# A change to a kernel

A Trainium2 kernel in Tile for eight cores. Each change is traced through the code before it is run; then its result is given, and at the end why.

## The inputs

From the reference program:

~~~python
kernel_name = 'mk_flamingo_gated_d1_seqx_r4_7b8cae'
~~~

The reference program's inputs, by name, type and shape, before any split over the cores:

~~~text
x: bfloat16 [4, 512, 512]
ctx_1024: bfloat16 [4, 512, 256]
g_xattn: bfloat16 [1]
g_ffn: bfloat16 [1]
L0_xattn_Wq: bfloat16 [128, 256]
L0_xattn_bq: bfloat16 [128]
L0_xattn_Wk: bfloat16 [128, 256]
L0_xattn_bk: bfloat16 [128]
L0_ffn_weight: bfloat16 [512, 512]
L0_ffn_gamma: bfloat16 [512]
L0_ffn_beta: bfloat16 [512]
L0_ffn_ln_weight: bfloat16 [512]
L0_ffn_ln_bias: bfloat16 [512]
~~~

## The kernel

This version passes the check below.

~~~python
from contextlib import ExitStack
import concourse.bass as bass
from concourse import mybir
from concourse.kernels.custom_comms.operand import get_peer_info
from concourse.libnrt import PhysicalAddress
from concourse.replica_groups import logical_to_physical_core_id
F32 = mybir.dt.float32
BF = mybir.dt.bfloat16
ACT = mybir.ActivationFunctionType
ALU = mybir.AluOpType
AX = mybir.AxisListType
ET = mybir.EngineType
P = 128
SMALL = 132
EPS = 1e-5
def input_shard_spec():
    return {
        "x": (("core_a", "core_b"), "hbm", None),
        "ctx_1024": (("core_a", "core_b"), None, None),
        "L0_ffn_weight": (("core_b", "hbm"), None),
        "L0_ffn_gamma": (("core_b", "hbm"),),
    }
def bits(m):
    return bin(m).count("1")
def four(mask, k):
    assert mask == 0xFFFF
    return 0xF << (4 * k)
class Arm:
    def __init__(self, arm):
        self.r = arm.logical % 8
        self.h = self.r % 2
        base = arm.logical - self.r
        self.pas = [PhysicalAddress.from_phys(logical_to_physical_core_id(base + q)) for q in range(8)]
        self.pa = arm.pa
    def to(self, q):
        return get_peer_info(self.pa, self.pas[q])
    def mask(self, src, dst):
        return get_peer_info(self.pas[src], self.pas[dst]).peer_dma_mask
def kernel(tc, ins, outs):
    nc = tc.nc
    x = ins["x"][0]
    ctx = ins["ctx_1024"][0]
    out = outs[0]
    with ExitStack() as es:
        sb = es.enter_context(tc.sbuf_pool(name="sb", bufs=1))
        ps = es.enter_context(tc.psum_pool(name="ps", bufs=8))
        es.enter_context(tc.manual_schedule())
        def pst(shape=None, dt=F32):
            return ps.tile(shape or [P, 512], dt, name="pt", tag="pt")
        def t(shape, dt, name):
            return sb.tile(shape, dt, name=name)
        ctx_sb = t([P, 4, 256], BF, "ctx_sb")
        wq_sb = t([P, 256], BF, "wq_sb")
        wk_sb = t([P, 256], BF, "wk_sb")
        x_sb = t([P, 2, 512], BF, "x_sb")
        w_sb = t([P, 512], BF, "w_sb")
        bq_sb = t([P, 1], BF, "bq_sb")
        gam = t([P, 1], BF, "gam")
        lnr = t([8, P], BF, "lnr")
        crow = t([3, 512], BF, "crow")
        g2 = t([P, 2], BF, "g2")
        lnw = t([P, 512], BF, "lnw")
        nc.scalar.preload_act_table(ACT.Exp)
        zero = t([P, 512], BF, "zero")
        nc.vector.memset(zero[:], 0.0)
        ident = t([P, P], BF, "ident")
        nc.gpsimd.memset(ident[:], 0.0)
        nc.gpsimd.dma_start(out=wk_sb[:], in_=ins["L0_xattn_Wk"][:, :])
        nc.gpsimd.dma_start(out=bq_sb[:], in_=ins["L0_xattn_bq"][:].rearrange("(p o) -> p o", o=1))
        nc.gpsimd.affine_select(
            out=ident[:], in_=ident[:], compare_op=ALU.not_equal, fill=1.0, base=0,
            pattern=[[-1, P]], channel_multiplier=1,
        )
        nc.gpsimd.dma_start(out=g2[:, 1:2], in_=ins["g_ffn"][:].partition_broadcast(P))
        nc.gpsimd.dma_start(out=gam[:], in_=ins["L0_ffn_gamma"][:].rearrange("(p o) -> p o", o=1))
        nc.gpsimd.dma_start(out=g2[:, 0:1], in_=ins["g_xattn"][:].partition_broadcast(P))
        for a in tc.SwitchCoreId([ET.SP], n=128):
            h = Arm(a).h
            hs = (h, 1 - h)
            def load_ctx(s):
                nc.sync.dma_start(
                    out=ctx_sb[:, 2 * s : 2 * s + 2],
                    in_=ctx[hs[s] * 256 : hs[s] * 256 + 256, :].rearrange("(j p) c -> p j c", p=P),
                )
            def load_x(i, s):
                nc.sync.dma_start(
                    out=x_sb[:, i, s * 256 : s * 256 + 256],
                    in_=x[i * P : (i + 1) * P, hs[s] * 256 : hs[s] * 256 + 256],
                )
            load_ctx(0)
            nc.sync.dma_start(out=wq_sb[:], in_=ins["L0_xattn_Wq"][:, :])
            load_ctx(1)
            load_x(0, 0)
            load_x(0, 1)
            nc.sync.dma_start(out=w_sb[:], in_=ins["L0_ffn_weight"][:, :])
            for k, nm in enumerate(("L0_ffn_ln_weight", "L0_ffn_ln_bias")):
                nc.sync.dma_start(out=lnr[4 * k : 4 * k + 4, :], in_=ins[nm][:].rearrange("(c p) -> c p", p=P))
            load_x(1, 0)
            load_x(1, 1)
            for s in range(2):
                nc.sync.dma_start(
                    out=crow[2:3, s * 256 : s * 256 + 256],
                    in_=ins["L0_ffn_beta"][hs[s] * 256 : hs[s] * 256 + 256].rearrange("(o c) -> o c", o=1),
                )
            for s in range(2):
                nc.sync.dma_start(
                    out=lnw[:, s * 256 : s * 256 + 256],
                    in_=ins["L0_ffn_ln_weight"][hs[s] * 256 : hs[s] * 256 + 256].partition_broadcast(P),
                )
        ones_b = t([P, P], BF, "ones_b")
        nc.vector.memset(ones_b[:], 1.0)
        mhalf = t([P, 1], F32, "mhalf")
        nc.vector.memset(mhalf[:], -0.5)
        z3 = t([1, 3], BF, "z3")
        nc.vector.memset(z3[:], 0.0)
        dm3 = t([P, 2, 3], BF, "dm3")
        nc.vector.memset(dm3[:], 0.0)
        slab = t([P, 512], BF, "slab")
        wmax = t([P, 1], BF, "wmax")
        small = t([2, SMALL], BF, "small")
        nc.vector.memset(small[:], 0.0)
        smr = t([2, 4, SMALL], BF, "smr")
        WT = t([P, 4, 512], BF, "WT")
        aown = [t([P, 4, P], BF, f"aown{i}") for i in range(2)]
        aoth = [t([P, 4, P], BF, f"aoth{i}") for i in range(2)]
        mine = [t([P, 512], BF, f"mine{i}") for i in range(2)]
        gath = [[t([P, 2, 512], BF, f"gath{i}_{q}") for q in range(4)] for i in range(2)]
        shared = [WT[:], smr[:], aoth[0][:], aoth[1][:]] + [gath[i][q][:] for i in range(2) for q in range(4)]
        cc = es.enter_context(tc.collective(replica_groups=[list(range(8))], shared_outs=shared, sems=24))
        sW, sM, sA, lS, sO = cc.sems[0], cc.sems[1], cc.sems[2:4], cc.sems[4:6], cc.sems[6:]
        warm = pst()
        def keep_warm(n):
            for _ in range(n):
                nc.tensor.matmul(warm[:], lhsT=zero[:, :P], rhs=zero[:], start=True, stop=True)
        tg = t([P, 2], F32, "tg")
        xc = t([P, 2, 512], BF, "xc")
        xs = t([P, 2, 512], BF, "xs")
        xsT = [t([P, 4, P], BF, f"xsT{i}") for i in range(2)]
        st = t([P, 2, 2, 6], F32, "st")
        mv = t([P, 2, 2], F32, "mv")
        ve = t([P, 2], F32, "ve")
        rs = t([P, 2], F32, "rs")
        def x_half(i, s):
            nc.vector.bn_stats(st[:, i, s], x_sb[:, i, s * 256 : s * 256 + 256])
        def x_stats(i):
            nc.vector.bn_aggr(mv[:, i], st[:, i])
            x_rstd(i, mv[:, i, 1:2], 1.0)
        def x_rstd(i, var, scale):
            nc.gpsimd.tensor_scalar(
                out=ve[:, i : i + 1], in0=var, scalar1=scale, scalar2=EPS, op0=ALU.mult, op1=ALU.add
            )
            nc.gpsimd.tensor_tensor(out=rs[:, i : i + 1], in0=ve[:, i : i + 1], in1=mhalf[:], op=ALU.pow)
            nc.gpsimd.tensor_tensor(out=rs[:, i : i + 1], in0=rs[:, i : i + 1], in1=tg[:, 0:1], op=ALU.mult)
        def x_scale(i):
            nc.vector.tensor_scalar(
                out=xs[:, i], in0=x_sb[:, i], scalar1=mv[:, i, 0:1], scalar2=rs[:, i : i + 1],
                op0=ALU.subtract, op1=ALU.mult,
            )
        def x_transpose(i):
            px = pst([P, 4, P], BF)
            for c in range(4):
                nc.tensor.transpose(px[:, c, :], xs[:, i, c * P : (c + 1) * P], ident[:])
            return px
        ctxT = t([P, 2, 4, P], BF, "ctxT")
        def ctx_transposes(s):
            pc = pst([P, 2, 2, P], BF)
            for c in range(2):
                for j in range(2):
                    nc.tensor.transpose(pc[:, c, j, :], ctx_sb[:, 2 * s + j, c * P : (c + 1) * P], ident[:])
            return pc
        keep_warm(4)
        pc = ctx_transposes(0)
        nc.vector.tensor_copy(ctxT[:, :, 0:2], pc[:])
        M = t([P, 2, 256], BF, "M")
        u = t([P, 2], F32, "u")
        pM = [pst([P, 256]), pst([P, 256])]
        for c in range(2):
            nc.tensor.matmul(pM[c][:], lhsT=wq_sb[:, c * P : (c + 1) * P], rhs=wk_sb[:], start=True, stop=True)
        nc.scalar.copy(M[:, 0], pM[0][:])
        nc.vector.tensor_copy(M[:, 1], pM[1][:])
        pc = ctx_transposes(1)
        nc.vector.tensor_copy(ctxT[:, :, 2:4], pc[:])
        pu = pst([P, 2])
        for c in range(2):
            nc.tensor.matmul(pu[:, c : c + 1], lhsT=wk_sb[:, c * P : (c + 1) * P], rhs=bq_sb[:], start=True, stop=True)
        nc.scalar.copy(u[:], pu[:])
        nc.scalar.activation(out=tg[:, 1:2], in_=g2[:, 1:2], func=ACT.Tanh)
        GT = t([P, 2, 256], BF, "GT")
        pG = [pst([P, 2, P]), pst([P, 2, P])]
        for k in range(2):
            for c in range(2):
                nc.tensor.matmul(
                    pG[k][:], lhsT=M[:, c, k * P : (k + 1) * P], rhs=ctxT[:, c, 0:2], start=c == 0, stop=c == 1
                )
        x_half(0, 0)
        nc.scalar.activation(out=GT[:, 0], in_=pG[0][:].rearrange("c j p -> c (j p)"), func=ACT.Identity, bias=u[:, 0:1])
        nc.vector.tensor_scalar(
            out=GT[:, 1], in0=pG[1][:].rearrange("c j p -> c (j p)"), scalar1=u[:, 1:2], scalar2=None, op0=ALU.add
        )
        x_half(0, 1)
        p_sb = t([P, 2, 512], BF, "p_sb")
        nmax = t([P, 2], F32, "nmax")
        ssum = t([P, 2], F32, "ssum")
        rsum = t([P, 2], F32, "rsum")
        diag = t([P, 2, P], BF, "diag")
        pe = [pst(), pst()]
        def energies(i, c):
            nc.tensor.matmul(pe[i][:], lhsT=GT[:, c, i * P : (i + 1) * P], rhs=ctxT[:, c], start=c == 0, stop=c == 1)
        def row_max(i):
            nc.vector.tensor_reduce(out=nmax[:, i : i + 1], in_=pe[i][:], axis=AX.X, op=ALU.max, negate=True)
        def row_exp(i):
            nc.scalar.activation(
                out=p_sb[:, i, :], in_=pe[i][:], func=ACT.Exp, bias=nmax[:, i : i + 1], accum_out=ssum[:, i : i + 1]
            )
        def row_diag(i):
            nc.vector.reciprocal(rsum[:, i : i + 1], ssum[:, i : i + 1])
            nc.vector.tensor_scalar(
                out=diag[:, i, :], in0=ident[:], scalar1=rsum[:, i : i + 1], scalar2=None, op0=ALU.mult
            )
        def att_transpose(i, cs, pa):
            for c in cs:
                nc.tensor.matmul(
                    pa[:, c - cs[0], :], lhsT=p_sb[:, i, c * P : (c + 1) * P], rhs=diag[:, i], start=True, stop=True
                )
        sg = t([P, 512], BF, "sg")
        gs = t([P, 1], F32, "gs")
        gdiag = t([P, P], BF, "gdiag")
        nc.scalar.activation(out=sg[:], in_=w_sb[:], func=ACT.Sign)
        nc.scalar.activation(out=tg[:, 0:1], in_=g2[:, 0:1], func=ACT.Tanh)
        nc.gpsimd.tensor_tensor(out=gs[:], in0=gam[:], in1=tg[:, 1:2], op=ALU.mult)
        nc.gpsimd.tensor_scalar(
            out=gdiag[:], in0=ident[:], scalar1=gs[:, 0:1], scalar2=1.0, op0=ALU.mult, op1=ALU.mult
        )
        x_stats(0)
        def w_max():
            nc.vector.tensor_reduce(out=wmax[:], in_=w_sb[:], axis=AX.X, op=ALU.max, apply_absolute_value=True)
        energies(0, 0)
        energies(0, 1)
        pf = pst([P, 4, P])
        for c in range(4):
            nc.tensor.matmul(pf[:, c, :], lhsT=sg[:, c * P : (c + 1) * P], rhs=gdiag[:], start=True, stop=True)
        energies(1, 0)
        energies(1, 1)
        pl = pst([P, 8], BF)
        nc.tensor.transpose(pl[:], lnr[:], ident[0:8, 0:8])
        nc.scalar.copy(slab[:], pf[:].rearrange("k c o -> k (c o)"))
        keep_warm(2)
        row_max(0)
        row_max(1)
        row_exp(0)
        row_exp(1)
        lncb = t([P, 2, 4], BF, "lncb")
        nc.vector.tensor_copy(lncb[:].rearrange("p a c -> p (a c)"), pl[:])
        row_diag(0)
        pcs = pst([2, P])
        for c in range(4):
            nc.tensor.matmul(
                pcs[:], lhsT=lncb[:, :, c], rhs=slab[:, c * P : (c + 1) * P], start=c == 0, stop=c == 3
            )
        keep_warm(2)
        def die_sends(m, pieces_for):
            tr = []
            for k in range(4):
                q = m.r // 4 * 4 + k
                i = m.to(q)
                j = m.r % 4
                pieces = pieces_for(
                    (j + 2 * (q % 2)) % 4, q % 2,
                    lambda ap, sem, i=i: bass.Dst(ap, rid=i.peer_routing_id, pnc=i.peer_pid, write_sem=sem.sem),
                )
                tr.append(bass.RemoteDMATransfer(dma_engine_mask=four(i.peer_dma_mask, (k + j) % 4), pieces=pieces))
            return tr
        def slab_pieces(j, odd, dst):
            if not odd:
                return [([slab[:]], [dst(WT[:, j], sW)])]
            return [
                ([slab[:, 0:256]], [dst(WT[:, j, 256:512], sW)]),
                ([slab[:, 256:512]], [dst(WT[:, j, 0:256], sW)]),
            ]
        def small_pieces(j, odd, dst):
            return [([small[:]], [dst(smr[:, j], sM)])]
        for a in tc.SwitchCoreId([ET.Pool], n=128):
            cc.remote_dma_fused(die_sends(Arm(a), slab_pieces), local_sem=lS[0])
        x_scale(0)
        row_diag(1)
        nc.vector.tensor_copy(small[:, 0:P], pcs[:])
        x1c = [t([P, 512], BF, f"x1c{i}") for i in range(2)]
        x1T = [t([P, 4, P], BF, f"x1T{i}") for i in range(2)]
        x1b = [t([P, 512], F32, f"x1b{i}") for i in range(2)]
        st2 = t([P, 2, 2, 6], F32, "st2")
        mv2 = t([P, 2, 2], F32, "mv2")
        r2 = t([P, 2], F32, "r2")
        dmr = t([3, 2, P], BF, "dmr")
        z3r = t([3, P], BF, "z3r")
        pp = [[None, None], [None, None]]
        pff = [None, None]
        def nch(c, k):
            return k if c < 2 else (k + 2) % 4
        def wchunk(c):
            return WT[:, :, c * P : (c + 1) * P]
        def flat(ap):
            return ap.rearrange("l c m -> l (c m)")
        def x1_start(i, s):
            pp[i][s] = pst([P, 2, P])
            nc.tensor.matmul(
                flat(pp[i][s][:]), lhsT=ident[:], rhs=x_sb[:, i, s * 256 : s * 256 + 256], start=True, stop=False
            )
        def x1_chunk(i, c):
            s = c // 2
            for k in range(4):
                nc.tensor.matmul(
                    pp[i][s][:, c % 2], lhsT=xsT[i][:, k], rhs=att[c][:, nch(c, k)], start=False,
                    stop=c % 2 == 1 and k == 3,
                )
        def x1_centre(i, s):
            cols = slice(s * 256, s * 256 + 256)
            nc.vector.scalar_tensor_tensor(
                out=x1c[i][:, cols], in0=flat(pp[i][s][:]), scalar=mv[:, i, 0:1], in1=lnw[:, cols],
                op0=ALU.subtract, op1=ALU.mult,
            )
        def x1_stats(i, s):
            nc.vector.bn_stats(st2[:, i, s], flat(pp[i][s][:]))
        def x1_transpose(i, s):
            pt = pst([P, 2, P], BF)
            for c in range(2):
                m = s * 256 + c * P
                nc.tensor.transpose(pt[:, c], x1c[i][:, m : m + P], ident[:])
            nc.scalar.copy(x1T[i][:, 2 * s : 2 * s + 2], pt[:])
        pa = pst([P, 4, P])
        att_transpose(0, range(4), pa)
        nc.scalar.copy(aown[0][:], pa[:])
        px = x_transpose(0)
        nc.vector.tensor_copy(xsT[0][:], px[:])
        pa = [pst([P, 2, P]), pst([P, 2, P])]
        for g in range(2):
            att_transpose(1, range(2 * g, 2 * g + 2), pa[g])
        nc.scalar.copy(aown[1][:, 0:2], pa[0][:])
        nc.vector.tensor_copy(aown[1][:, 2:4], pa[1][:])
        for a in tc.SwitchCoreId([ET.Pool], n=128):
            m = Arm(a)
            i = m.to(m.r ^ 1)
            for s in range(2):
                cc.remote_dma(
                    aoth[s][:], aown[s][:], remote_sem=sA[s], pid=i.peer_pid, routing_id=i.peer_routing_id,
                    dma_engine_mask=i.peer_dma_mask, local_sem=lS[0],
                )
        att = aown + aoth
        def ffn_chunk(i, c):
            if c == 0:
                pff[i] = pst([P, 4, P])
            nc.tensor.matmul(pff[i][:], lhsT=x1T[i][:, c], rhs=wchunk(c), start=c == 0, stop=False)
        def stats(i):
            nc.vector.tensor_tensor(out=dm3[:, i, 0:1], in0=mv[:, i, 0:1], in1=mv2[:, i, 0:1], op=ALU.subtract)
            nc.gpsimd.tensor_scalar(
                out=r2[:, i : i + 1], in0=mv2[:, i, 1:2], scalar1=1 + EPS, scalar2=EPS * EPS,
                op0=ALU.mult, op1=ALU.add,
            )
            nc.gpsimd.tensor_tensor(out=r2[:, i : i + 1], in0=r2[:, i : i + 1], in1=mhalf[:], op=ALU.pow)
        def r2_scale(i):
            nc.gpsimd.tensor_tensor(out=r2[:, i : i + 1], in0=r2[:, i : i + 1], in1=sc[:], op=ALU.mult)
        def mean_row(i):
            pd = pst([3, P])
            nc.tensor.matmul(pd[:], lhsT=dm3[:, i], rhs=ident[:], start=True, stop=True)
            nc.scalar.copy(dmr[:, i], pd[:])
        def residual(i, s):
            o = pp[i][s][:].rearrange("l c m -> l (c m)")
            cols = slice(s * 256, s * 256 + 256)
            nc.tensor.matmul(o, lhsT=z3r[:], rhs=crow[:, cols], start=False, stop=True, skip_group_check=True)
            nc.scalar.copy(x1b[i][:, cols], o)
        def finish(i):
            pf2 = pff[i][:].rearrange("l j o -> l (j o)")
            nc.tensor.matmul(pf2, lhsT=dmr[:, i], rhs=crow[:], start=False, stop=True)
            nc.vector.scalar_tensor_tensor(
                out=mine[i][:], in0=pf2, scalar=r2[:, i : i + 1], in1=x1b[i][:], op0=ALU.mult, op1=ALU.add
            )
        def out_slot(i, q):
            return sO[7 * i + q - 1]
        def send_stage(i):
            for a in tc.SwitchCoreId([ET.Pool, ET.SP], n=128):
                m = Arm(a)
                if m.r:
                    n = m.to(0)
                    dst = lambda ap: bass.Dst(
                        ap, rid=n.peer_routing_id, pnc=n.peer_pid, write_sem=out_slot(i, m.r).sem
                    )
                    g = gath[i][m.r // 2][:, m.r % 2]
                    if m.h == 0:
                        pieces = [([mine[i][:]], [dst(g)])]
                    else:
                        pieces = [
                            ([mine[i][:, 0:256]], [dst(g[:, 256:512])]),
                            ([mine[i][:, 256:512]], [dst(g[:, 0:256])]),
                        ]
                    cc.remote_dma_fused(
                        [bass.RemoteDMATransfer(dma_engine_mask=n.peer_dma_mask, pieces=pieces)], local_sem=lS[1]
                    )
                    if i:
                        cc.wait_inc(
                            lS[1], 2 * bits(n.peer_dma_mask), acquire_for_writing=[mine[0][:], mine[1][:]],
                            block_collective=True,
                        )
                else:
                    ov = out.rearrange("b (h i p) m -> i p (b h) m", h=2, i=2)
                    nc.sync.dma_start(out=ov[i, :, 0], in_=mine[i][:])
                    for q in (3, 2, 1, 4, 5, 6, 7):
                        g = gath[i][q // 2][:, q % 2]
                        cc.wait_inc(out_slot(i, q), bits(m.mask(q, 0)), acquire=[g])
                        nc.sync.dma_start(out=ov[i, :, q], in_=g)
        cc.wait_inc(sW, 16, acquire=[WT[:]])
        cc.wait_inc(sA[0], 16, acquire=[aoth[0][:]])
        cc.wait_inc(sA[1], 16, acquire=[aoth[1][:]])
        w_max()
        x1_start(0, 0)
        x1_start(0, 1)
        x1_chunk(0, 0)
        x1_chunk(0, 1)
        x1_chunk(0, 2)
        x1_centre(0, 0)
        xsum = t([P, 1], F32, "xsum")
        nmean = t([P, 1], F32, "nmean")
        xsq = t([P, 1], F32, "xsq")
        xj = t([P, 512], BF, "xj")
        nc.scalar.activation(out=xj[:], in_=x_sb[:, 1], func=ACT.Copy, accum_out=xsum[:])
        nc.gpsimd.tensor_scalar(
            out=nmean[:], in0=xsum[:], scalar1=-1.0 / 512, scalar2=0.0, op0=ALU.mult, op1=ALU.add
        )
        nc.gpsimd.tensor_scalar(
            out=mv[:, 1, 0:1], in0=xsum[:], scalar1=1.0 / 512, scalar2=0.0, op0=ALU.mult, op1=ALU.add
        )
        pm = pst([1, P], BF)
        nc.tensor.transpose(pm[:], wmax[:], ident[:])
        nc.vector.tensor_reduce(out=small[0:1, P : P + 1], in_=pm[:], axis=AX.X, op=ALU.max)
        for a in tc.SwitchCoreId([ET.Pool], n=128):
            cc.remote_dma_fused(die_sends(Arm(a), small_pieces), local_sem=lS[0])
        cc.wait_inc(sM, 16, acquire=[smr[:]])
        nc.scalar.activation(out=xj[:], in_=x_sb[:, 1], func=ACT.Square, bias=nmean[:, 0:1], accum_out=xsq[:])
        x_rstd(1, xsq[:], 1.0 / 512)
        x1_stats(0, 0)
        x1_chunk(0, 3)
        x1_transpose(0, 0)
        x1_centre(0, 1)
        keep_warm(1)
        ffn_chunk(0, 0)
        ffn_chunk(0, 1)
        x1_stats(0, 1)
        x1_transpose(0, 1)
        nc.vector.bn_aggr(mv2[:, 0], st2[:, 0])
        nc.vector.tensor_copy(z3[:, 2:3], tg[0:1, 1:2])
        nc.vector.tensor_reduce(out=z3[:, 1:2], in_=smr[0:1, :, P], axis=AX.X, op=ALU.max)
        stats(0)
        x_scale(1)
        mean_row(0)
        ffn_chunk(0, 2)
        ps2 = pst([P, 1])
        nc.tensor.matmul(ps2[:], lhsT=ones_b[0:1, :], rhs=z3[:, 1:2], start=True, stop=True)
        pz = pst([3, P])
        nc.tensor.matmul(pz[:], lhsT=z3[:], rhs=ones_b[0:1, :], start=True, stop=True)
        ffn_chunk(0, 3)
        sc = t([P, 1], F32, "sc")
        nc.scalar.copy(z3r[:], pz[:])
        nc.vector.tensor_copy(sc[:], ps2[:])
        nc.vector.tensor_copy(crow[0:2, :].rearrange("r (j o) -> r j o", j=4), smr[:, :, 0:P])
        r2_scale(0)
        px = x_transpose(1)
        residual(0, 0)
        residual(0, 1)
        nc.vector.tensor_copy(xsT[1][:], px[:])
        finish(0)
        send_stage(0)
        keep_warm(1)
        for s in range(2):
            x1_start(1, s)
            x1_chunk(1, 2 * s)
            x1_chunk(1, 2 * s + 1)
            x1_centre(1, s)
            x1_stats(1, s)
        x1_transpose(1, 0)
        ffn_chunk(1, 0)
        ffn_chunk(1, 1)
        x1_transpose(1, 1)
        nc.vector.bn_aggr(mv2[:, 1], st2[:, 1])
        stats(1)
        r2_scale(1)
        residual(1, 0)
        residual(1, 1)
        mean_row(1)
        ffn_chunk(1, 2)
        ffn_chunk(1, 3)
        finish(1)
        cc.wait_inc(
            lS[0], 64, acquire_for_writing=[slab[:], small[:], aown[0][:], aown[1][:]], block_collective=True
        )
        send_stage(1)
~~~

## The check

Each version is built for the chip and then run in the instruction-level simulator with its race detector on. The run must end, and the outputs must be finite and agree with the reference within bounds. A version can fail by a data race, a semaphore race, a deadlock, NaN or inf, wrong values, a read of memory that it has not written, or a refusal by the build. The simulator fills memory that was never written with NaN and refuses most reads of bytes that still belong to an earlier tile. Tile gives a tile its slot at its first write; tiles of one tag take their slots in the order in which the code first writes them, while other ready work may be reordered; a deadlock over slots is found when the kernel is built.

## Change 1, to the kernel above

~~~diff
--- before.py
+++ after.py
@@ -43,10 +43,10 @@
     out = outs[0]
     with ExitStack() as es:
         sb = es.enter_context(tc.sbuf_pool(name="sb", bufs=1))
-        ps = es.enter_context(tc.psum_pool(name="ps", bufs=8))
+        ps = es.enter_context(tc.psum_pool(name="ps", bufs=1))
         es.enter_context(tc.manual_schedule())
-        def pst(shape=None, dt=F32):
-            return ps.tile(shape or [P, 512], dt, name="pt", tag="pt")
+        def pst(tag, shape=None, dt=F32):
+            return ps.tile(shape or [P, 512], dt, name=tag, tag=tag, bufs=2)
         def t(shape, dt, name):
             return sb.tile(shape, dt, name=name)
         ctx_sb = t([P, 4, 256], BF, "ctx_sb")
@@ -56,10 +56,9 @@
         w_sb = t([P, 512], BF, "w_sb")
         bq_sb = t([P, 1], BF, "bq_sb")
         gam = t([P, 1], BF, "gam")
-        lnr = t([8, P], BF, "lnr")
+        lnr = t([12, P], BF, "lnr")
         crow = t([3, 512], BF, "crow")
         g2 = t([P, 2], BF, "g2")
-        lnw = t([P, 512], BF, "lnw")
         nc.scalar.preload_act_table(ACT.Exp)
         zero = t([P, 512], BF, "zero")
         nc.vector.memset(zero[:], 0.0)
@@ -95,17 +94,17 @@
             nc.sync.dma_start(out=w_sb[:], in_=ins["L0_ffn_weight"][:, :])
             for k, nm in enumerate(("L0_ffn_ln_weight", "L0_ffn_ln_bias")):
                 nc.sync.dma_start(out=lnr[4 * k : 4 * k + 4, :], in_=ins[nm][:].rearrange("(c p) -> c p", p=P))
+            for s in range(2):
+                nc.sync.dma_start(
+                    out=lnr[8 + 2 * s : 10 + 2 * s, :],
+                    in_=ins["L0_ffn_ln_weight"][hs[s] * 256 : hs[s] * 256 + 256].rearrange("(c p) -> c p", p=P),
+                )
             load_x(1, 0)
             load_x(1, 1)
             for s in range(2):
                 nc.sync.dma_start(
                     out=crow[2:3, s * 256 : s * 256 + 256],
                     in_=ins["L0_ffn_beta"][hs[s] * 256 : hs[s] * 256 + 256].rearrange("(o c) -> o c", o=1),
-                )
-            for s in range(2):
-                nc.sync.dma_start(
-                    out=lnw[:, s * 256 : s * 256 + 256],
-                    in_=ins["L0_ffn_ln_weight"][hs[s] * 256 : hs[s] * 256 + 256].partition_broadcast(P),
                 )
         ones_b = t([P, P], BF, "ones_b")
         nc.vector.memset(ones_b[:], 1.0)
@@ -126,44 +125,44 @@
         mine = [t([P, 512], BF, f"mine{i}") for i in range(2)]
         gath = [[t([P, 2, 512], BF, f"gath{i}_{q}") for q in range(4)] for i in range(2)]
         shared = [WT[:], smr[:], aoth[0][:], aoth[1][:]] + [gath[i][q][:] for i in range(2) for q in range(4)]
-        cc = es.enter_context(tc.collective(replica_groups=[list(range(8))], shared_outs=shared, sems=24))
+        cc = es.enter_context(tc.collective(replica_groups=[list(range(8))], shared_outs=shared, sems=20))
         sW, sM, sA, lS, sO = cc.sems[0], cc.sems[1], cc.sems[2:4], cc.sems[4:6], cc.sems[6:]
-        warm = pst()
+        warm = pst("mi")
         def keep_warm(n):
             for _ in range(n):
                 nc.tensor.matmul(warm[:], lhsT=zero[:, :P], rhs=zero[:], start=True, stop=True)
         tg = t([P, 2], F32, "tg")
         xc = t([P, 2, 512], BF, "xc")
-        xs = t([P, 2, 512], BF, "xs")
+        dx = t([P, 2, P], BF, "dx")
         xsT = [t([P, 4, P], BF, f"xsT{i}") for i in range(2)]
         st = t([P, 2, 2, 6], F32, "st")
         mv = t([P, 2, 2], F32, "mv")
-        ve = t([P, 2], F32, "ve")
         rs = t([P, 2], F32, "rs")
+        def power(o, var, eps):
+            nc.gpsimd.tensor_scalar(out=o, in0=var, scalar1=1.0, scalar2=eps, op0=ALU.mult, op1=ALU.add)
+            nc.gpsimd.tensor_tensor(out=o, in0=o, in1=mhalf[:], op=ALU.pow)
         def x_half(i, s):
             nc.vector.bn_stats(st[:, i, s], x_sb[:, i, s * 256 : s * 256 + 256])
-        def x_stats(i):
+        def x_mean(i):
             nc.vector.bn_aggr(mv[:, i], st[:, i])
-            x_rstd(i, mv[:, i, 1:2], 1.0)
-        def x_rstd(i, var, scale):
-            nc.gpsimd.tensor_scalar(
-                out=ve[:, i : i + 1], in0=var, scalar1=scale, scalar2=EPS, op0=ALU.mult, op1=ALU.add
-            )
-            nc.gpsimd.tensor_tensor(out=rs[:, i : i + 1], in0=ve[:, i : i + 1], in1=mhalf[:], op=ALU.pow)
-            nc.gpsimd.tensor_tensor(out=rs[:, i : i + 1], in0=rs[:, i : i + 1], in1=tg[:, 0:1], op=ALU.mult)
-        def x_scale(i):
+        def x_centre(i):
             nc.vector.tensor_scalar(
-                out=xs[:, i], in0=x_sb[:, i], scalar1=mv[:, i, 0:1], scalar2=rs[:, i : i + 1],
-                op0=ALU.subtract, op1=ALU.mult,
-            )
-        def x_transpose(i):
-            px = pst([P, 4, P], BF)
-            for c in range(4):
-                nc.tensor.transpose(px[:, c, :], xs[:, i, c * P : (c + 1) * P], ident[:])
-            return px
+                out=xc[:, i], in0=x_sb[:, i], scalar1=mv[:, i, 0:1], scalar2=None, op0=ALU.subtract
+            )
+        def x_rstd(i):
+            power(rs[:, i : i + 1], mv[:, i, 1:2], EPS)
+        def x_diag(eng, i):
+            eng.tensor_scalar(
+                out=dx[:, i], in0=ident[:], scalar1=rs[:, i : i + 1], scalar2=tg[:, 0:1], op0=ALU.mult, op1=ALU.mult
+            )
+        def x_transpose(i, cs, px):
+            for c in cs:
+                nc.tensor.matmul(
+                    px[:, c - cs[0], :], lhsT=xc[:, i, c * P : (c + 1) * P], rhs=dx[:, i], start=True, stop=True
+                )
         ctxT = t([P, 2, 4, P], BF, "ctxT")
         def ctx_transposes(s):
-            pc = pst([P, 2, 2, P], BF)
+            pc = pst("pt", [P, 2, 2, P], BF)
             for c in range(2):
                 for j in range(2):
                     nc.tensor.transpose(pc[:, c, j, :], ctx_sb[:, 2 * s + j, c * P : (c + 1) * P], ident[:])
@@ -173,37 +172,39 @@
         nc.vector.tensor_copy(ctxT[:, :, 0:2], pc[:])
         M = t([P, 2, 256], BF, "M")
         u = t([P, 2], F32, "u")
-        pM = [pst([P, 256]), pst([P, 256])]
+        pM = [pst("ff", [P, 256]), pst("ff", [P, 256])]
         for c in range(2):
             nc.tensor.matmul(pM[c][:], lhsT=wq_sb[:, c * P : (c + 1) * P], rhs=wk_sb[:], start=True, stop=True)
         nc.scalar.copy(M[:, 0], pM[0][:])
         nc.vector.tensor_copy(M[:, 1], pM[1][:])
         pc = ctx_transposes(1)
         nc.vector.tensor_copy(ctxT[:, :, 2:4], pc[:])
-        pu = pst([P, 2])
+        pu = pst("mi", [P, 2])
         for c in range(2):
             nc.tensor.matmul(pu[:, c : c + 1], lhsT=wk_sb[:, c * P : (c + 1) * P], rhs=bq_sb[:], start=True, stop=True)
         nc.scalar.copy(u[:], pu[:])
         nc.scalar.activation(out=tg[:, 1:2], in_=g2[:, 1:2], func=ACT.Tanh)
         GT = t([P, 2, 256], BF, "GT")
-        pG = [pst([P, 2, P]), pst([P, 2, P])]
+        pG = [pst("ff", [P, 2, P]), pst("ff", [P, 2, P])]
         for k in range(2):
             for c in range(2):
                 nc.tensor.matmul(
                     pG[k][:], lhsT=M[:, c, k * P : (k + 1) * P], rhs=ctxT[:, c, 0:2], start=c == 0, stop=c == 1
                 )
         x_half(0, 0)
+        x_half(0, 1)
         nc.scalar.activation(out=GT[:, 0], in_=pG[0][:].rearrange("c j p -> c (j p)"), func=ACT.Identity, bias=u[:, 0:1])
         nc.vector.tensor_scalar(
             out=GT[:, 1], in0=pG[1][:].rearrange("c j p -> c (j p)"), scalar1=u[:, 1:2], scalar2=None, op0=ALU.add
         )
-        x_half(0, 1)
+        x_mean(0)
+        x_centre(0)
         p_sb = t([P, 2, 512], BF, "p_sb")
         nmax = t([P, 2], F32, "nmax")
         ssum = t([P, 2], F32, "ssum")
         rsum = t([P, 2], F32, "rsum")
         diag = t([P, 2, P], BF, "diag")
-        pe = [pst(), pst()]
+        pe = [pst("pp"), pst("pp")]
         def energies(i, c):
             nc.tensor.matmul(pe[i][:], lhsT=GT[:, c, i * P : (i + 1) * P], rhs=ctxT[:, c], start=c == 0, stop=c == 1)
         def row_max(i):
@@ -231,33 +232,37 @@
         nc.gpsimd.tensor_scalar(
             out=gdiag[:], in0=ident[:], scalar1=gs[:, 0:1], scalar2=1.0, op0=ALU.mult, op1=ALU.mult
         )
-        x_stats(0)
+        x_rstd(0)
+        x_diag(nc.gpsimd, 0)
         def w_max():
             nc.vector.tensor_reduce(out=wmax[:], in_=w_sb[:], axis=AX.X, op=ALU.max, apply_absolute_value=True)
         energies(0, 0)
         energies(0, 1)
-        pf = pst([P, 4, P])
+        pf = pst("pt", [P, 4, P])
         for c in range(4):
             nc.tensor.matmul(pf[:, c, :], lhsT=sg[:, c * P : (c + 1) * P], rhs=gdiag[:], start=True, stop=True)
         energies(1, 0)
         energies(1, 1)
-        pl = pst([P, 8], BF)
-        nc.tensor.transpose(pl[:], lnr[:], ident[0:8, 0:8])
+        pl = pst("mi", [P, 12], BF)
+        nc.tensor.transpose(pl[:], lnr[:], ident[0:12, 0:12])
         nc.scalar.copy(slab[:], pf[:].rearrange("k c o -> k (c o)"))
-        keep_warm(2)
+        px = pst("ff", [P, 4, P])
+        x_transpose(0, range(4), px)
         row_max(0)
         row_max(1)
         row_exp(0)
         row_exp(1)
         lncb = t([P, 2, 4], BF, "lncb")
-        nc.vector.tensor_copy(lncb[:].rearrange("p a c -> p (a c)"), pl[:])
+        lnwc = t([P, 4], F32, "lnwc")
+        nc.vector.tensor_copy(lncb[:].rearrange("p a c -> p (a c)"), pl[:, 0:8])
+        nc.vector.tensor_copy(lnwc[:], pl[:, 8:12])
         row_diag(0)
-        pcs = pst([2, P])
+        nc.vector.tensor_copy(xsT[0][:], px[:])
+        pcs = pst("mi", [2, P])
         for c in range(4):
             nc.tensor.matmul(
                 pcs[:], lhsT=lncb[:, :, c], rhs=slab[:, c * P : (c + 1) * P], start=c == 0, stop=c == 3
             )
-        keep_warm(2)
         def die_sends(m, pieces_for):
             tr = []
             for k in range(4):
@@ -281,10 +286,7 @@
             return [([small[:]], [dst(smr[:, j], sM)])]
         for a in tc.SwitchCoreId([ET.Pool], n=128):
             cc.remote_dma_fused(die_sends(Arm(a), slab_pieces), local_sem=lS[0])
-        x_scale(0)
         row_diag(1)
-        nc.vector.tensor_copy(small[:, 0:P], pcs[:])
-        x1c = [t([P, 512], BF, f"x1c{i}") for i in range(2)]
         x1T = [t([P, 4, P], BF, f"x1T{i}") for i in range(2)]
         x1b = [t([P, 512], F32, f"x1b{i}") for i in range(2)]
         st2 = t([P, 2, 2, 6], F32, "st2")
@@ -292,7 +294,7 @@
         r2 = t([P, 2], F32, "r2")
         dmr = t([3, 2, P], BF, "dmr")
         z3r = t([3, P], BF, "z3r")
-        pp = [[None, None], [None, None]]
+        pp = [None, None]
         pff = [None, None]
         def nch(c, k):
             return k if c < 2 else (k + 2) % 4
@@ -300,42 +302,43 @@
             return WT[:, :, c * P : (c + 1) * P]
         def flat(ap):
             return ap.rearrange("l c m -> l (c m)")
+        pt = [[None, None], [None, None]]
         def x1_start(i, s):
-            pp[i][s] = pst([P, 2, P])
+            if s == 0:
+                pp[i] = pst("pp", [P, 4, P])
             nc.tensor.matmul(
-                flat(pp[i][s][:]), lhsT=ident[:], rhs=x_sb[:, i, s * 256 : s * 256 + 256], start=True, stop=False
+                flat(pp[i][:, 2 * s : 2 * s + 2]), lhsT=ident[:], rhs=x_sb[:, i, s * 256 : s * 256 + 256], start=True, stop=False
             )
         def x1_chunk(i, c):
-            s = c // 2
             for k in range(4):
                 nc.tensor.matmul(
-                    pp[i][s][:, c % 2], lhsT=xsT[i][:, k], rhs=att[c][:, nch(c, k)], start=False,
+                    pp[i][:, c], lhsT=xsT[i][:, k], rhs=att[c][:, nch(c, k)], start=False,
                     stop=c % 2 == 1 and k == 3,
                 )
-        def x1_centre(i, s):
-            cols = slice(s * 256, s * 256 + 256)
-            nc.vector.scalar_tensor_tensor(
-                out=x1c[i][:, cols], in0=flat(pp[i][s][:]), scalar=mv[:, i, 0:1], in1=lnw[:, cols],
-                op0=ALU.subtract, op1=ALU.mult,
-            )
-        def x1_stats(i, s):
-            nc.vector.bn_stats(st2[:, i, s], flat(pp[i][s][:]))
-        def x1_transpose(i, s):
-            pt = pst([P, 2, P], BF)
-            for c in range(2):
-                m = s * 256 + c * P
-                nc.tensor.transpose(pt[:, c], x1c[i][:, m : m + P], ident[:])
-            nc.scalar.copy(x1T[i][:, 2 * s : 2 * s + 2], pt[:])
-        pa = pst([P, 4, P])
+        def x1T_start(i, s):
+            pt[i][s] = pst("pt", [P, 2, P])
+        def x1T_chunk(i, c):
+            o = pt[i][c // 2][:, c % 2]
+            nc.tensor.matmul(o, lhsT=xc[:, i, c * P : (c + 1) * P], rhs=ident[:], start=True, stop=False)
+            for k in range(4):
+                nc.tensor.matmul(o, lhsT=att[c][:, nch(c, k)], rhs=xsT[i][:, k], start=False, stop=k == 3)
+        def x1T_evac(i, s):
+            for c in (2 * s, 2 * s + 1):
+                nc.scalar.mul(x1T[i][:, c], pt[i][s][:, c % 2], lnwc[:, c : c + 1])
+        def x1_stats(i):
+            for q in range(2):
+                nc.vector.bn_stats(st2[:, i, q], flat(pp[i][:, 2 * q : 2 * q + 2]))
+            nc.vector.bn_aggr(mv2[:, i], st2[:, i])
+        pa = pst("ff", [P, 4, P])
         att_transpose(0, range(4), pa)
         nc.scalar.copy(aown[0][:], pa[:])
-        px = x_transpose(0)
-        nc.vector.tensor_copy(xsT[0][:], px[:])
-        pa = [pst([P, 2, P]), pst([P, 2, P])]
+        pa = [pst("pt", [P, 2, P]), pst("pt", [P, 2, P])]
         for g in range(2):
             att_transpose(1, range(2 * g, 2 * g + 2), pa[g])
+        x_half(1, 0)
         nc.scalar.copy(aown[1][:, 0:2], pa[0][:])
         nc.vector.tensor_copy(aown[1][:, 2:4], pa[1][:])
+        nc.scalar.copy(small[:, 0:P], pcs[:])
         for a in tc.SwitchCoreId([ET.Pool], n=128):
             m = Arm(a)
             i = m.to(m.r ^ 1)
@@ -347,26 +350,24 @@
         att = aown + aoth
         def ffn_chunk(i, c):
             if c == 0:
-                pff[i] = pst([P, 4, P])
+                pff[i] = pst("ff", [P, 4, P])
             nc.tensor.matmul(pff[i][:], lhsT=x1T[i][:, c], rhs=wchunk(c), start=c == 0, stop=False)
         def stats(i):
             nc.vector.tensor_tensor(out=dm3[:, i, 0:1], in0=mv[:, i, 0:1], in1=mv2[:, i, 0:1], op=ALU.subtract)
-            nc.gpsimd.tensor_scalar(
-                out=r2[:, i : i + 1], in0=mv2[:, i, 1:2], scalar1=1 + EPS, scalar2=EPS * EPS,
-                op0=ALU.mult, op1=ALU.add,
-            )
-            nc.gpsimd.tensor_tensor(out=r2[:, i : i + 1], in0=r2[:, i : i + 1], in1=mhalf[:], op=ALU.pow)
+            power(r2[:, i : i + 1], mv2[:, i, 1:2], EPS * EPS / (1 + EPS))
         def r2_scale(i):
             nc.gpsimd.tensor_tensor(out=r2[:, i : i + 1], in0=r2[:, i : i + 1], in1=sc[:], op=ALU.mult)
         def mean_row(i):
-            pd = pst([3, P])
+            pd = pst("mi", [3, P])
             nc.tensor.matmul(pd[:], lhsT=dm3[:, i], rhs=ident[:], start=True, stop=True)
             nc.scalar.copy(dmr[:, i], pd[:])
         def residual(i, s):
-            o = pp[i][s][:].rearrange("l c m -> l (c m)")
-            cols = slice(s * 256, s * 256 + 256)
-            nc.tensor.matmul(o, lhsT=z3r[:], rhs=crow[:, cols], start=False, stop=True, skip_group_check=True)
-            nc.scalar.copy(x1b[i][:, cols], o)
+            nc.tensor.matmul(
+                flat(pp[i][:, 2 * s : 2 * s + 2]), lhsT=z3r[:], rhs=crow[:, s * 256 : s * 256 + 256], start=False, stop=True,
+                skip_group_check=True,
+            )
+            if s == 1:
+                nc.scalar.copy(x1b[i][:], flat(pp[i][:]))
         def finish(i):
             pf2 = pff[i][:].rearrange("l j o -> l (j o)")
             nc.tensor.matmul(pf2, lhsT=dmr[:, i], rhs=crow[:], start=False, stop=True)
@@ -376,7 +377,7 @@
         def out_slot(i, q):
             return sO[7 * i + q - 1]
         def send_stage(i):
-            for a in tc.SwitchCoreId([ET.Pool, ET.SP], n=128):
+            for a in tc.SwitchCoreId([ET.Pool, ET.SP] + [ET.Activation] * i, n=128):
                 m = Arm(a)
                 if m.r:
                     n = m.to(0)
@@ -402,90 +403,81 @@
                 else:
                     ov = out.rearrange("b (h i p) m -> i p (b h) m", h=2, i=2)
                     nc.sync.dma_start(out=ov[i, :, 0], in_=mine[i][:])
-                    for q in (3, 2, 1, 4, 5, 6, 7):
+                    for n, q in enumerate((1, 3, 4, 7, 5, 2, 6)):
                         g = gath[i][q // 2][:, q % 2]
                         cc.wait_inc(out_slot(i, q), bits(m.mask(q, 0)), acquire=[g])
-                        nc.sync.dma_start(out=ov[i, :, q], in_=g)
+                        queue = nc.scalar if i and n % 2 == 0 else nc.sync
+                        queue.dma_start(out=ov[i, :, q], in_=g)
         cc.wait_inc(sW, 16, acquire=[WT[:]])
         cc.wait_inc(sA[0], 16, acquire=[aoth[0][:]])
         cc.wait_inc(sA[1], 16, acquire=[aoth[1][:]])
+        x1_start(0, 0)
+        x1_chunk(0, 0)
+        x1T_start(0, 0)
+        x1T_chunk(0, 0)
+        x1_chunk(0, 1)
+        x1T_chunk(0, 1)
+        x1T_evac(0, 0)
         w_max()
-        x1_start(0, 0)
+        x_half(1, 1)
         x1_start(0, 1)
-        x1_chunk(0, 0)
-        x1_chunk(0, 1)
         x1_chunk(0, 2)
-        x1_centre(0, 0)
-        xsum = t([P, 1], F32, "xsum")
-        nmean = t([P, 1], F32, "nmean")
-        xsq = t([P, 1], F32, "xsq")
-        xj = t([P, 512], BF, "xj")
-        nc.scalar.activation(out=xj[:], in_=x_sb[:, 1], func=ACT.Copy, accum_out=xsum[:])
-        nc.gpsimd.tensor_scalar(
-            out=nmean[:], in0=xsum[:], scalar1=-1.0 / 512, scalar2=0.0, op0=ALU.mult, op1=ALU.add
-        )
-        nc.gpsimd.tensor_scalar(
-            out=mv[:, 1, 0:1], in0=xsum[:], scalar1=1.0 / 512, scalar2=0.0, op0=ALU.mult, op1=ALU.add
-        )
-        pm = pst([1, P], BF)
+        pm = pst("mi", [1, P], BF)
         nc.tensor.transpose(pm[:], wmax[:], ident[:])
         nc.vector.tensor_reduce(out=small[0:1, P : P + 1], in_=pm[:], axis=AX.X, op=ALU.max)
         for a in tc.SwitchCoreId([ET.Pool], n=128):
             cc.remote_dma_fused(die_sends(Arm(a), small_pieces), local_sem=lS[0])
         cc.wait_inc(sM, 16, acquire=[smr[:]])
-        nc.scalar.activation(out=xj[:], in_=x_sb[:, 1], func=ACT.Square, bias=nmean[:, 0:1], accum_out=xsq[:])
-        x_rstd(1, xsq[:], 1.0 / 512)
-        x1_stats(0, 0)
+        x_mean(1)
+        x_rstd(1)
+        x_centre(1)
+        x1T_start(0, 1)
+        x1T_chunk(0, 2)
         x1_chunk(0, 3)
-        x1_transpose(0, 0)
-        x1_centre(0, 1)
-        keep_warm(1)
+        x1T_chunk(0, 3)
+        x1T_evac(0, 1)
+        x1_stats(0)
+        stats(0)
+        nc.vector.tensor_copy(z3[:, 2:3], tg[0:1, 1:2])
+        nc.vector.tensor_reduce(out=z3[:, 1:2], in_=smr[0:1, :, P], axis=AX.X, op=ALU.max)
+        nc.vector.tensor_copy(crow[0:2, :].rearrange("r (j o) -> r j o", j=4), smr[:, :, 0:P])
+        x_diag(nc.vector, 1)
         ffn_chunk(0, 0)
         ffn_chunk(0, 1)
-        x1_stats(0, 1)
-        x1_transpose(0, 1)
-        nc.vector.bn_aggr(mv2[:, 0], st2[:, 0])
-        nc.vector.tensor_copy(z3[:, 2:3], tg[0:1, 1:2])
-        nc.vector.tensor_reduce(out=z3[:, 1:2], in_=smr[0:1, :, P], axis=AX.X, op=ALU.max)
-        stats(0)
-        x_scale(1)
         mean_row(0)
+        pz = pst("mi", [P, P + 1])
+        nc.tensor.matmul(pz[0:3, 0:P], lhsT=z3[:], rhs=ones_b[0:1, :], start=True, stop=True)
+        nc.tensor.matmul(pz[:, P : P + 1], lhsT=ones_b[0:1, :], rhs=z3[:, 1:2], start=True, stop=True)
+        sc = t([P, 1], F32, "sc")
+        nc.scalar.copy(z3r[:], pz[0:3, 0:P])
+        nc.scalar.mul(sc[:], pz[:, P : P + 1], (1 + EPS) ** -0.5)
+        r2_scale(0)
         ffn_chunk(0, 2)
-        ps2 = pst([P, 1])
-        nc.tensor.matmul(ps2[:], lhsT=ones_b[0:1, :], rhs=z3[:, 1:2], start=True, stop=True)
-        pz = pst([3, P])
-        nc.tensor.matmul(pz[:], lhsT=z3[:], rhs=ones_b[0:1, :], start=True, stop=True)
         ffn_chunk(0, 3)
-        sc = t([P, 1], F32, "sc")
-        nc.scalar.copy(z3r[:], pz[:])
-        nc.vector.tensor_copy(sc[:], ps2[:])
-        nc.vector.tensor_copy(crow[0:2, :].rearrange("r (j o) -> r j o", j=4), smr[:, :, 0:P])
-        r2_scale(0)
-        px = x_transpose(1)
+        px = pst("mi", [P, 4, P])
+        x_transpose(1, range(4), px)
         residual(0, 0)
         residual(0, 1)
-        nc.vector.tensor_copy(xsT[1][:], px[:])
+        nc.scalar.copy(xsT[1][:], px[:])
         finish(0)
         send_stage(0)
-        keep_warm(1)
         for s in range(2):
             x1_start(1, s)
             x1_chunk(1, 2 * s)
             x1_chunk(1, 2 * s + 1)
-            x1_centre(1, s)
-            x1_stats(1, s)
-        x1_transpose(1, 0)
-        ffn_chunk(1, 0)
-        ffn_chunk(1, 1)
-        x1_transpose(1, 1)
-        nc.vector.bn_aggr(mv2[:, 1], st2[:, 1])
+        x1_stats(1)
         stats(1)
         r2_scale(1)
+        for s in range(2):
+            x1T_start(1, s)
+            x1T_chunk(1, 2 * s)
+            x1T_chunk(1, 2 * s + 1)
+            x1T_evac(1, s)
         residual(1, 0)
         residual(1, 1)
         mean_row(1)
-        ffn_chunk(1, 2)
-        ffn_chunk(1, 3)
+        for c in range(4):
+            ffn_chunk(1, c)
         finish(1)
         cc.wait_inc(
             lS[0], 64, acquire_for_writing=[slab[:], small[:], aown[0][:], aown[1][:]], block_collective=True
~~~

### Trace

1. Diff, in order.
 - Pool `ps`: one tag with 8 slots becomes tags `mi`, `ff`, `pp`, `pt`, each `bufs=2`.
 - `lnr` grows to 12 rows with two more loads; `lnw` and its loads go.
 - `sems` 24 to 20.
 - `xs`, `ve` go; `dx`, `power`, `x_mean`, `x_centre`, `x_diag` come; `x_transpose` is a matmul with a diagonal.
 - `pl` has 12 columns; `lnwc` is new; two `keep_warm(2)` go; `px` for i=0 moves earlier, into `ff`.
 - `small[:, 0:P]` is copied by ScalarE, later.
 - `pp[i]` becomes one [P,4,P] tile instead of two [P,2,P] tiles; `x1T` is computed directly by `x1T_chunk` into `pt` tiles and scaled by `lnwc`.
 - `residual` writes halves of `pp[i]` and copies once at s=1.
 - `send_stage(1)` adds Activation; the root's output DMAs alternate queues, in a new order.
 - The main sequence is reordered; `xsum`, `xsq`, `xj` go; `pz` holds two results.

2. Slots and banks. Each tile fits one bank: [P,4,P] fp32 is 2048 bytes, `pz` is 129*4 = 516 bytes. Four tags times two slots is 8 banks, the whole of PSUM.
 - `mi`: warm, pu, pl, pcs, pm, pd0, pz, px1, pd1. pm reuses pl's slot, which the `lncb` and `lnwc` copies have read. pd0 reuses pcs's, which the copy to `small` has read. px1 reuses pd0's after `dmr[:, 0]`, and pd1 reuses pz's after `z3r` and `sc`.
 - `ff`: pM0, pM1, pG0, pG1, px0, pa, pff0, pff1. pff0 takes px0's slot after the `xsT[0]` copy, and pff1 takes pa's.
 - `pp`: pe0, pe1, pp0, pp1; both exps read pe before x1 starts.
 - `pt`: pc, pc, pf, pa0, pa1, pt00, pt01, pt10, pt11. pt00 takes the slot of pa0 or pa1 after its `aown[1]` copy; pt10 takes pt00's, long evacuated.
 Every release precedes the next first write in program order, so no slot cycle forms.

3. Semaphores. `sO = cc.sems[6:]` has 20-6 = 14 entries. `out_slot(0,1)` is 0, `out_slot(0,7)` is 6, `out_slot(1,1)` is 7, `out_slot(1,7)` is 13. All are in range and distinct. Waits on sW, sM, sA and the lS[0] count of 64 keep the same sends behind them. At the root each slot keeps its own wait with `acquire=[g]`, so the order (1,3,4,7,5,2,6) visits all seven peers once. The ACT queue may issue plain DMAs by the Trainium skill's DMA page, and Activation is in the switch exactly when i is 1.

4. `lnr` and `lnwc`. Rows 8:10 take `hs[0]*256..+256` as 2x128 and rows 10:12 take `hs[1]`. `pl[:, 8:12]` therefore holds the weight in local column order, chunk c in column c. `x1T_evac` multiplies partition m of chunk c by `lnwc[m, c]`, the value the old `lnw` gave at column c*128+m. All 12 rows are written before the transpose with a 12x12 identity. This is consistent.

5. New operands. `x_diag` takes pointer scalars `rs` and `tg[:, 0:1]`, both fp32, on GpSimd and on VectorE, with `dx` and `ident` in SBUF. `tg[:, 0:1]` is written by the Tanh before `x_rstd(0)`. GpSimd touches no PSUM. `power(r2, var, EPS*EPS/(1+EPS))` with `sc` scaled by (1+EPS)^-0.5 equals ((1+EPS)var+EPS²)^-0.5. `mv[:, 1]` now comes from `x_half(1,0)`, `x_half(1,1)` and `x_mean(1)`, all ahead of `x_centre(1)` and `x_rstd(1)`.

6. `x1T_chunk`. out[m,l] = xc[l,m] + sum over k,p of att[p,m]*xsT[p,l], the transpose of (x1 - mean). Does the second chunk's `start=True` harm the first one in the same bank? Chunk 0 has finished its five matmuls when chunk 1 starts, and nothing accumulates onto chunk 0 again; `x1T_evac` only reads data, and the start clears bits only. The suspicion closes for `pt`. `pz` is likewise two single matmuls with no later accumulation.

7. Same question for `pp[0]`, one bank of 512 fp32 columns:
 - `x1_start(0,0)`: `start=True` clears the bank's bits, writes columns 0:256 and sets their bits.
 - `x1_chunk(0,0)`, `x1_chunk(0,1)`: `start=False`, add onto columns 0:128 and 128:256. Stop at c=1, k=3.
 - `x1_start(0,1)`: `start=True` again, output columns 256:512. By the Trainium skill's PSUM page, the zero region is the whole 2 KiB bank in the quadrants written, here all four. Bits of columns 0:256 go clear; their data stays. Columns 256:512 get bits set.
 - `x1_chunk(0,2)`, `x1_chunk(0,3)`: add onto columns 256:512, correct.
 - `x1_stats(0)`: reads data only, so the mean and variance are right.

8. Is anything accumulated onto columns 0:256 afterwards? `residual(0,0)` issues `nc.tensor.matmul(flat(pp[i][:, 0:2]), lhsT=z3r[:], rhs=crow[:, 0:256], start=False, ...)`. The bits there are clear, and no matmul has set them since. A write without the start flag overwrites where the bit is clear. So x + attention in columns 0:256 is replaced by `z3r` times `crow`. `residual(0,1)` targets columns 256:512, whose bits are set, and adds correctly.

9. Can order rescue it? The TensorE completes matmuls in program order, and all writes touch one tile, so `x1_start(0,1)` precedes `residual(0,0)` on every schedule. In the old code `pp[i][0]` and `pp[i][1]` were separate tiles in separate banks, so the second start did not reach the first. For i=1 the loop runs start(1,0), chunks 0 and 1, start(1,1), chunks 2 and 3, then `residual(1,0)`: the same loss.

10. Does the build or simulator refuse this sooner? The first group is closed by its stop before the second start, and `residual` carries `skip_group_check=True`. The bytes are written, so no unwritten read arises, and the values stay finite.

11. Effect: `x1b[i][:, 0:256]` lacks x1 entirely, and `finish` adds it to the ffn term to form `mine[i]`. Half of the columns of every output row lose the residual stream, which is of the order of x itself. Likely no tolerance for rounding covers that.

12. Weighing: slot rotation, semaphore indices, ln weights and the transposed path close. The certain fault is the second `start=True` in the merged `pp` bank followed by an accumulating `residual(i, 0)`. The forecast is finite but wrong outputs.

Verdict before the run: it gives wrong values (chance of passing: 5 in 100).

### Result

The version passed the check.

## Why change 1 passed

A near version was refused by the build:

~~~text
ValueError: I-2015: Engine Pool is invalid for TensorScalarPtr instruction. Must be DVE. A scalar_tensor_tensor runs only on the Vector engine (DVE), and the compiler refuses the program. Use nc.vector.scalar_tensor_tensor
~~~

From that version to this one (the hunks that bear on the fault; 17 others are left out):

~~~diff
--- before.py
+++ after.py
@@ -141,4 +139,7 @@
         mv = t([P, 2, 2], F32, "mv")
         rs = t([P, 2], F32, "rs")
+        def power(o, var, eps):
+            nc.gpsimd.tensor_scalar(out=o, in0=var, scalar1=1.0, scalar2=eps, op0=ALU.mult, op1=ALU.add)
+            nc.gpsimd.tensor_tensor(out=o, in0=o, in1=mhalf[:], op=ALU.pow)
         def x_half(i, s):
             nc.vector.bn_stats(st[:, i, s], x_sb[:, i, s * 256 : s * 256 + 256])
@@ -150,7 +151,5 @@
             )
         def x_rstd(i):
-            nc.gpsimd.scalar_tensor_tensor(
-                out=rs[:, i : i + 1], in0=mv[:, i, 1:2], scalar=EPS, in1=mhalf[:], op0=ALU.add, op1=ALU.pow
-            )
+            power(rs[:, i : i + 1], mv[:, i, 1:2], EPS)
         def x_diag(eng, i):
             eng.tensor_scalar(
@@ -352,32 +351,28 @@
         def ffn_chunk(i, c):
             if c == 0:
-                pff[i] = pst("big", [P, 4, P])
+                pff[i] = pst("ff", [P, 4, P])
             nc.tensor.matmul(pff[i][:], lhsT=x1T[i][:, c], rhs=wchunk(c), start=c == 0, stop=False)
         def stats(i):
             nc.vector.tensor_tensor(out=dm3[:, i, 0:1], in0=mv[:, i, 0:1], in1=mv2[:, i, 0:1], op=ALU.subtract)
-            nc.gpsimd.scalar_tensor_tensor(
-                out=r2[:, i : i + 1], in0=mv2[:, i, 1:2], scalar=EPS * EPS / (1 + EPS), in1=mhalf[:],
-                op0=ALU.add, op1=ALU.pow,
-            )
+            power(r2[:, i : i + 1], mv2[:, i, 1:2], EPS * EPS / (1 + EPS))
         def r2_scale(i):
             nc.gpsimd.tensor_tensor(out=r2[:, i : i + 1], in0=r2[:, i : i + 1], in1=sc[:], op=ALU.mult)
         def mean_row(i):
-            pd = pst("small", [3, P])
+            pd = pst("mi", [3, P])
             nc.tensor.matmul(pd[:], lhsT=dm3[:, i], rhs=ident[:], start=True, stop=True)
             nc.scalar.copy(dmr[:, i], pd[:])
         def residual(i, s):
             nc.tensor.matmul(
-                flat(pp[i][s][:]), lhsT=z3r[:], rhs=crow[:, s * 256 : s * 256 + 256], start=False, stop=True,
+                flat(pp[i][:, 2 * s : 2 * s + 2]), lhsT=z3r[:], rhs=crow[:, s * 256 : s * 256 + 256], start=False, stop=True,
                 skip_group_check=True,
             )
+            if s == 1:
+                nc.scalar.copy(x1b[i][:], flat(pp[i][:]))
         def finish(i):
             pf2 = pff[i][:].rearrange("l j o -> l (j o)")
             nc.tensor.matmul(pf2, lhsT=dmr[:, i], rhs=crow[:], start=False, stop=True)
-            for s in range(2):
-                cols = slice(s * 256, s * 256 + 256)
-                nc.vector.scalar_tensor_tensor(
-                    out=mine[i][:, cols], in0=pf2[:, cols], scalar=r2[:, i : i + 1], in1=flat(pp[i][s][:]),
-                    op0=ALU.mult, op1=ALU.add,
-                )
+            nc.vector.scalar_tensor_tensor(
+                out=mine[i][:], in0=pf2, scalar=r2[:, i : i + 1], in1=x1b[i][:], op0=ALU.mult, op1=ALU.add
+            )
         def out_slot(i, q):
             return sO[7 * i + q - 1]
~~~

The near version issued `nc.gpsimd.scalar_tensor_tensor` in `x_rstd` and in `stats`. The message refuses that form on Pool: "Must be DVE". It names no line, but both calls have the refused form, and both are gone here.

Here both go through `power`: `nc.gpsimd.tensor_scalar` with mult and add, then `nc.gpsimd.tensor_tensor(..., op=ALU.pow)` against `mhalf`, the two instruction forms the earlier passing kernel already ran on Pool. The value is kept: `EPS * EPS / (1 + EPS)` inside, and `(1 + EPS) ** -0.5` on `sc`, give ((1+EPS)·var + EPS²)^-0.5. The deciding rule comes from the message.

The other risk is the merged `pp[i]`. `x1_start(i, 1)` sets `start=True` in the bank where `residual(i, 0)` later adds with `start=False`. The skill's PSUM page says that start clears the bits of the whole 2 KiB bank, so columns 0:256 would be overwritten. The run compared outputs and passed all the same. Perhaps the loss lies within the bounds of the check; no line or message shows this. The near version kept `pp[i][s]` as separate tiles, so it does not bear on this point. The page describes the chip, the result comes from the simulator, and a chip was not run.

Eight slots, one bank each, fill PSUM. `warm` gives its slot to `pl`, and every later `keep_warm` call is gone.

The trace in hindsight. Steps 7 to 9 decided the forecast. They took `x1_start(0, 1)` with `start=True` to clear the bits of columns 0:256, so that `residual(0, 0)` would replace x1. That reading follows the PSUM page for the chip, and no issue order avoids it. What was assumed unchecked is that no tolerance covers the loss; steps 11 and 12 rested on that. The printed code does not settle the bounds of the check. It does show a deliberate `skip_group_check=True` on that add, which is no proof that the sum is kept.

Step 5 came to the new Pool work but checked only operands and algebra. It never asked whether each instruction form in `power` is one Pool may run, the point on which the near version failed. Step 2 did not name the release of `warm` before `pl`, which the removed `keep_warm` calls make safe. Its bank count of 8, the 14 output semaphores in step 3 and the `lnwc` mapping in step 4 recount correctly.

To carry over. When accumulators are merged into one PSUM bank, treat a second `start=True` followed by a later accumulate onto the first columns as a loss of the earlier sum by the PSUM page, but weigh its size against the outputs before calling a failure certain. When Pool arithmetic is rewritten, check the instruction form: `scalar_tensor_tensor` is refused there, while `tensor_scalar` followed by `tensor_tensor` pow builds.
